# A change to a kernel

A Trainium2 kernel in raw Bass. Each change is traced through the code before it is run; then its result is given, and at the end why.

## The inputs

From the reference program:

~~~python
kernel_name = 'mk_xattn_seq_d4_seqx_r8_8b941d'
~~~

The reference program's inputs, by name, type and shape:

~~~text
x: float32 [8, 256, 256]
ctx_1024: float32 [8, 1601, 128]
pos_1xS: int32 [1, 256]
mask_BxS_ik0: int32 [8, 256]
mask_BxS2_bk0: bool [8, 1601]
L0_xattn_ln_in_w: float32 [256]
L0_xattn_ln_post_attn_w: float32 [256]
L0_xattn_ln_post_cross_w: float32 [256]
L0_xattn_v_qkv: float32 [256, 768]
L0_xattn_l_qkv: float32 [256, 768]
L0_xattn_v_dense: float32 [256, 256]
L0_xattn_l_dense: float32 [256, 256]
L0_xattn_cq_w: float32 [256, 128]
L0_xattn_ckv_w: float32 [128, 256]
L0_xattn_cdense_w: float32 [128, 256]
L0_xattn_v_gate: float32 [256, 688]
L0_xattn_v_up: float32 [256, 688]
L0_xattn_v_down: float32 [688, 256]
L0_xattn_l_gate: float32 [256, 688]
L0_xattn_l_up: float32 [256, 688]
L0_xattn_l_down: float32 [688, 256]
L1_xattn_ln_q_g: float32 [256]
L1_xattn_ln_q_b: float32 [256]
L1_xattn_Wq: float32 [256, 1024]
L1_xattn_Wkv: float32 [128, 2048]
L1_xattn_Wo: float32 [1024, 256]
L1_xattn_attn_gate: float32 [1]
L1_xattn_ln_ff_g: float32 [256]
L1_xattn_ln_ff_b: float32 [256]
L1_xattn_W1: float32 [256, 1024]
L1_xattn_W2: float32 [1024, 256]
L1_xattn_ff_gate: float32 [1]
L2_xattn_W_mem: float32 [256, 128]
L2_xattn_W_gate: float32 [256, 512]
L2_xattn_b_gate: float32 [256]
L2_xattn_norm_w: float32 [256]
L3_xattn_W_mem: float32 [256, 128]
L3_xattn_W_gate: float32 [256, 512]
L3_xattn_b_gate: float32 [256]
L3_xattn_norm_w: float32 [256]
~~~

## The kernel

This version passes the check below. Parts that the changes do not touch are left out, as marked.

~~~python
import numpy as np
import concourse.bass as bass
from concourse import mybir
from contextlib import ExitStack
F32, F32R, BF16 = mybir.dt.float32, mybir.dt.float32r, mybir.dt.bfloat16
I32, U8 = mybir.dt.int32, mybir.dt.uint8
ACT, ALU, AX = mybir.ActivationFunctionType, mybir.AluOpType, mybir.AxisListType
P = 128
B, S, D = 8, 256, 256
DC = D // P
C = 128
NK = 1601
KT = -(-NK // P)
KLAST = NK - (KT - 1) * P
NKP = NK + NK % 2
MW = -(-NKP // 4)
NC = 4
KCH = [(i * (NKP // 8 * 2), NKP // 8 * 2 if i < NC - 1 else NKP - i * (NKP // 8 * 2)) for i in range(NC)]
# ... lines 19 to 25 left out
class Phase:
# ... lines 27 to 40 left out
    def sb(self, name, shape, dt=F32):
        return self.stack.enter_context(self.nc.sbuf_tensor(f"{self.name}_{name}", shape, dt))
    def banks(self, name, n, width=512):
        return [self.stack.enter_context(self.nc.psum_tensor(f"{self.name}_{name}{k}", [P, width], F32))
                for k in range(n)]
# ... lines 46 to 280 left out
    def batch(b, p, last=False):
# ... lines 282 to 298 left out
def self_attention(nc, c, q_d, k_d, v_d, out_d):
    with Phase(nc, "self") as ph:
# ... lines 301 to 308 left out
        av, rsum, out = ph.sb("av", [P, S]), ph.sb("rsum", [P, S]), ph.sb("out", [P, 2, S])
        max_ps, s0_ps, s1_ps, av_ps, sum_ps = (ph.banks(n, m) for n, m in (("max", 2), ("s0", 2), ("s1", 1), ("av", 1), ("sum", 1)))
        loaded, stored = ph.sems2("loaded"), ph.sems2("stored")
        kr_ready, qd_ready, qdr_ready, max_ready, maxed, diag_ready = (
# ... lines 313 to 316 left out
        with nc.Block() as block:
# ... lines 318 to 403 left out
            def _(pe):
                prime(pe, max_ready, s0_ready, s1_ready, av_ready, sum_ready)
                def maxima(u, heads):
                    b, p, g, n = u
                    if 0 in heads:
                        pe.wait_ge(kr_ready, b + 1 + PRIME)
                        pe.wait_ge(qdr_ready, n + 1 + PRIME)
                    for j in heads:
                        pe.wait_ge(maxed, n * 4 + j - 1 + PRIME)
                        for t in range(2):
                            o = max_ps[j % 2][:, t * S:(t + 1) * S]
                            nc.tensor.matmul(o, qd_r[:, j, t * P:(t + 1) * P], k_r[:, p, g // 2], start=True, stop=False)
                            last = nc.tensor.matmul(o, c["ident_b"][:], c["causal"][:, t], start=False, stop=True)
                        last.then_inc(max_ready, 1)
                def scores(u, t):
                    b, p, g, n = u
                    lo = t * P
                    for h in range(2):
                        if t == 0:
                            o = s0_ps[h][:].rearrange("p (h s) -> p h s", h=2)
                        else:
                            o = s1_ps[0][:, h * 2 * P:(h + 1) * 2 * P].rearrange("p (h s) -> p h s", h=2)
                        two = slice(2 * h, 2 * h + 2)
                        nc.tensor.matmul(o, k[:, p, g // 2, t * P:(t + 1) * P], qd[:, g % 2, two, lo:S], start=True, stop=False)
                        nc.tensor.matmul(o[:, :, 0:P], c["ident_b"][:],
                                         c["causal_tb"][:, t, lo:lo + P].unsqueeze(1).to_broadcast([P, 2, P]),
                                         start=False, stop=False)
                        last = nc.tensor.matmul(o, c["ones_r"][:], diag[:, g % 2, two, lo:S], start=False, stop=True)
                    last.then_inc(s1_ready if t else s0_ready, 1)
# ... lines 433 to 777 left out
def cross_attention_0(nc, src, c, q_d, out_d):
    with Phase(nc, "cross0") as ph:
# ... lines 780 to 785 left out
        partmax, negmax = ph.sb("partmax", [P, 2, 2, 2, NC]), ph.sb("negmax", [P, 2, 4])
        diag = ph.sb("diag", [P, 4, S], F32R)
        probs = ph.sb("probs", [P, 4, 4, S])
        av, ln_sum = ph.sb("av", [P, S]), ph.sb("ln_sum", [P, S])
        rsum, out = ph.sb("rsum", [P, S]), ph.sb("out", [P, 2, S])
        m_ps, s_ps, av_ps = ph.banks("m", 2, 1024), ph.banks("s", 3), ph.banks("av", 1)[0]
# ... lines 792 to 795 left out
        max_ready, maxed, negmax_ready, diag_ready, shift_ready, shifted = (
            ph.sem(n) for n in ("max_ready", "maxed", "negmax_ready", "diag_ready", "shift_ready", "shifted"))
        s_ready, probs_ready, probs_used, av_copied, sum_ready, rsum_ready, out_ready = (
            ph.sem(n) for n in ("s_ready", "probs_ready", "probs_used", "av_copied", "sum_ready", "rsum_ready", "out_ready"))
        NM = 4 * NC
        ROWS = (slice(0, 64), slice(64, P))
        K_PAIR = ((0, NKP // 8 * 2), (NKP // 8 * 4, (NKP - NKP // 8 * 4) // 2))
# ... lines 803 to 817 left out
        with nc.Block() as block:
# ... lines 819 to 877 left out
            def _(act):
# ... lines 879 to 888 left out
                def values(u, i):
                    b, p, g, n = u
                    act.wait_ge(vp_ready, b * 2 + i + 1 + PRIME)
                    if i == 0:
                        counted(act, probs_used, (b - 1) * NG * KT)
                    full = KT - 1 - 8 if i else 8
                    last = nc.scalar.activation(
                        v[:, p, 8 * i:8 * i + full, :, 0:CHD],
                        m_ps[V_SET[i]][:, 0:full * C].rearrange("p (t h d) -> p t h d", t=full, h=NH), ACT.Copy)
                    if i:
                        last = nc.scalar.activation(
                            v[0:KLAST, p, KT - 1, :, 0:CHD],
                            m_ps[V_SET[i]][0:KLAST, full * C:(full + 1) * C].rearrange("p (h d) -> p h d", h=NH), ACT.Copy)
                    last.then_inc(cv_ready, 1)
                def exponentials(of_tile, r):
# ... lines 904 to 909 left out
                    nc.scalar.activation(probs[0:w, buf, 2 * r:2 * r + 2],
                                         s_ps[bank(of_tile, r)][0:w].rearrange("p (h s) -> p h s", h=2),
                                         ACT.Exp, scale=CHD ** -0.5).then_inc(probs_ready, 1)
                def copy_av(u):
                    b, p, g, n = u
                    act.wait_ge(probs_used, (n + 1) * KT + PRIME)
                    act.wait_ge(out_ready, n + PRIME)
                    nc.scalar.activation(av[:], av_ps[:, 0:S], ACT.Copy).then_inc(av_copied, 1)
# ... lines 918 to 969 left out
            def _(dve):
                prime(dve, k_ready, maxed, negmax_ready, shifted)
                def k_half(u, i, h):
                    b, p, g, n = u
                    k0, w = K_PAIR[i]
                    dve.wait_ge(k_high_ready, n * 4 + 2 * i + h + 1 + PRIME)
                    nc.vector.scalar_tensor_tensor(ks[:, g, k0 + h * w:k0 + (h + 1) * w], m_ps[K_SET[i]][:, h * 512:h * 512 + w],
                                                   c["low"][:, 1:2], k_high[:, i, h, 0:w], ALU.mult, ALU.add).then_inc(k_ready, 1)
                def maxima(u, q):
                    b, p, g, n = u
                    (jt, i), w = divmod(q, NC), KCH[q % NC][1]
                    if q == 0:
                        dve.wait_ge(negmax_ready, n * 2 - 1 + PRIME)
                    dve.wait_ge(max_ready, n * NM + q + 1 + PRIME)
                    if q == 8:
                        dve.wait_ge(negmax_ready, n * 2 + PRIME)
                    nc.vector.tensor_reduce(partmax[:, :, jt // 2, jt % 2, i:i + 1], m_pair(M_SET[q], w), AX.X, ALU.max
                                            ).then_inc(maxed, 1)
                def negative_maxima(u, j):
                    b, p, g, n = u
                    dve.wait_ge(maxed, n * NM + 8 * j + 8 + PRIME)
# ... lines 991 to 993 left out
                def add_shift(u):
                    b, p, g, n = u
                    dve.wait_ge(shift_ready, n + 1 + PRIME)
                    nc.vector.tensor_tensor(qd[:, g].rearrange("p j s -> p (j s)"), m_ps[SHIFT_SET][:, 0:2 * S],
                                            qd[:, g].rearrange("p j s -> p (j s)"), ALU.add).then_inc(shifted, 1)
# ... lines 999 to 1035 left out
            def _(pe):
                prime(pe, kp_ready, vp_ready, max_ready, shift_ready, s_ready, probs_used, sum_ready)
                pe.wait_ge(w_ready, 32)
                def k_chunk(u, i, h):
                    b, p, g, n = u
                    k0, w = K_PAIR[i]
# ... lines 1042 to 1054 left out
                def maxima(u, q):
                    b, p, g, n = u
                    (jt, i), (k0, w) = divmod(q, NC), KCH[q % NC]
                    j, t = divmod(jt, 2)
                    if q == 0:
                        pe.wait_ge(k_ready, (n + 1) * 4 + PRIME)
                        pe.wait_ge(q_loaded[g % 2], (b * 2 + g // 2 + 1) * 64)
                    for r in range(2):
                        last = nc.tensor.matmul(m_ps[M_SET[q]][:, r * 512:r * 512 + w], qd[ROWS[r], g, j, t * P:(t + 1) * P],
                                                ks[ROWS[r], g, k0:k0 + w], start=True, stop=True)
                    last.then_inc(max_ready, 1)
# ... lines 1066 to 1072 left out
                def scores(of_tile):
                    (b, p, g, n), t = of_tile
                    w = width(t)
                    if t == 0:
                        pe.wait_ge(shifted, n + 1 + PRIME)
                    for r in range(2):
                        k = g * KT * 2 + 2 * t + r
                        pe.wait_ge(probs_ready, b * NG * KT * 2 + (k - 2 if k > 2 else (-1, 0, 0)[k]) + PRIME)
                        nc.tensor.matmul(s_ps[bank(of_tile, r)][0:w], ks[ROWS[r], g, t * P:t * P + w], qd[ROWS[r], g],
                                         start=True, stop=True).then_inc(s_ready, 1)
                def values(of_tile):
                    (b, p, g, n), t = of_tile
                    w = width(t)
                    pe.wait_ge(probs_ready, (n * KT + t + 1) * 2 + PRIME)
                    if t == 0:
                        pe.wait_ge(cv_ready, (b + 1) * 2 + PRIME)
                        pe.wait_ge(av_copied, n + PRIME)
                    for j in range(4):
                        last = nc.tensor.matmul(av_ps[32 * j:32 * j + 32, 0:S], v[0:w, p, t, 4 * g + j],
                                                probs[0:w, (g * KT + t) % 4, j], start=(t == 0), stop=(t == KT - 1))
                    last.then_inc(probs_used, 1)
                def max_item(nxt, after, q):
# ... lines 1095 to 1097 left out
                    if q == 4:
                        pe.wait_ge(maxed, done + 4 + PRIME)
# ... lines 1100 to 1109 left out
                    else:
                        pe.wait_ge(maxed, done + SAME_SET[q] + PRIME)
                    maxima(nxt, q)
                def max_after_item(nxt, after, q):
                    if q == 3:
                        pe.wait_ge(shifted, nxt[3] + 1 + PRIME)
                    else:
                        pe.wait_ge(maxed, (after[3] * NM + 2 if q == 2 else nxt[3] * NM + 15 + q) + PRIME)
                    maxima(after, q)
                def ahead(u):
# ... lines 1120 to 1129 left out
                    for q in range(NM):
                        if q < 2:
                            pe.wait_ge(cv_ready, q + 1 + PRIME)
                        else:
                            pe.wait_ge(maxed, SAME_SET[q] + PRIME)
                        maxima(u, q)
                    pe.wait_ge(maxed, NM + PRIME)
                    shift(u)
                    for q in range(4):
                        if q == 3:
                            pe.wait_ge(maxed, NM + 1 + PRIME)
                        else:
                            pe.wait_ge(shifted, 1 + PRIME)
                            pe.wait_ge(maxed, NM + q + PRIME)
# ... lines 1144 to 1147 left out
                def step(u, nxt):
                    b, p, g, n = u
                    after = nxt and following(nxt, NG)
                    for t in range(1, KT + 1):
# ... lines 1152 to 1156 left out
                        if nxt and t == shift_at:
                            pe.wait_ge(maxed, (after[3] * NM + 1 if after else (n + 1) * NM + 15) + PRIME)
# ... lines 1159 to 1161 left out
                        if after and t in k_at:
                            pe.wait_ge(maxed, (n + 1) * NM + (5 if k_at[t] == 0 else 11) + PRIME)
# ... lines 1164 to 1170 left out
                        if nxt and nxt[2] == 0 and t == v_at:
                            for i in range(2):
                                pe.wait_ge(maxed, (n + 1) * NM + 8 + i + PRIME)
# ... lines 1174 to 1178 left out
                    if after:
                        pe.wait_ge(maxed, after[3] * NM + 3 + PRIME)
                    elif nxt:
                        pe.wait_ge(maxed, (n + 2) * NM + PRIME)
                    else:
                        pe.wait_ge(ln_ready, n + PRIME)
                    nc.tensor.matmul(m_ps[SUM_SET][:, 0:S], c["sum8"][:], av[:], start=True, stop=True).then_inc(sum_ready, 1)
# ... lines 1186 to 1189 left out
def cross_attention_1(nc, src, c, masked_d, q_d, out_d):
    with Phase(nc, "cross1") as ph:
# ... lines 1192 to 1197 left out
        partmax, negmax = ph.sb("partmax", [P, 4, NC]), ph.sb("negmax", [P, 4])
        diag = ph.sb("diag", [P, 2, S], F32R)
        bias = ph.sb("bias", [P, 2, KT])
        NPB = 8
        probs, acc = ph.sb("probs", [P, NPB, 2, S]), ph.sb("acc", [P, 2, 2, S])
        ln_sum = ph.sb("ln_sum", [P, S])
        av, rsum, out = ph.sb("av", [P, S]), ph.sb("rsum", [P, S]), ph.sb("out", [P, 2, S])
        s_ps, r_ps, av_ps = ph.banks("s", 2, 1024), ph.banks("r", 3), ph.banks("av", 1)[0]
# ... lines 1206 to 1209 left out
        max_ready, maxed, negmax_ready, diag_ready, shift_ready, shifted = (
            ph.sem(n) for n in ("max_ready", "maxed", "negmax_ready", "diag_ready", "shift_ready", "shifted"))
        s_ready, probs_ready, probs_used, added, av_copied, sum_ready, rsum_ready, out_ready = (
            ph.sem(n) for n in ("s_ready", "probs_ready", "probs_used", "added", "av_copied", "sum_ready", "rsum_ready", "out_ready"))
        NM = 4 * NC
        EARLY = 2 * PRIME
        ROWS = (slice(0, 64), slice(64, P))
        SETS = [range(t, min(t + 2, KT)) for t in range(0, KT, 2)]
        NS = len(SETS)
# ... lines 1219 to 1235 left out
        with nc.Block() as block:
# ... lines 1237 to 1266 left out
            def _(pool):
# ... lines 1268 to 1272 left out
                def add(u, t):
                    b, p, g, n = u
                    w = width(t)
                    pool.wait_ge(probs_ready, n * KT + t + 1 + PRIME)
                    if t == 1:
                        pool.wait_ge(sum_ready, n - 1 + PRIME)
                    else:
                        pool.wait_ge(added, n * (KT - 1) + t - 1 + EARLY)
                    slot = g * KT + t
                    left = probs[:, (slot - 1) % NPB] if t == 1 else acc[0:w, g % 2]
                    nc.gpsimd.tensor_tensor(acc[0:w, g % 2], left, probs[0:w, slot % NPB], ALU.add).then_inc(added, 1)
                def result(u):
# ... lines 1285 to 1288 left out
                    nc.gpsimd.tensor_tensor(out[:, g % 2], av[:], rsum[:], ALU.mult).then_inc(out_ready, 1)
# ... lines 1290 to 1305 left out
            def _(act):
                act.preload_act_table_set(EXP_LN)
                prime(act, kh_ready, v_ready, probs_ready, av_copied, ln_ready, rsum_ready)
                def k_high(u, i):
                    b, p, g, n = u
                    k0, w = KCH[i]
                    act.wait_ge(kp_ready, n * NC + i + 1 + PRIME)
                    counted(act, s_ready, (n - 2) * NS + SETS_READ[i])
                    nc.scalar.activation(k_hi[:, g % 2, k0:k0 + w], r_ps[K_BANK[i]][:, 0:w], ACT.Copy).then_inc(kh_ready, 1)
# ... lines 1315 to 1322 left out
                def exponential(u, t):
                    b, p, g, n = u
                    w, number, s = width(t), n * KT + t, t // 2
                    if t == 0 and g == 0:
                        act.wait_ge(bias_ready, b + 1)
                    act.wait_ge(s_ready, n * NS + s + 1 + PRIME)
                    act.wait_ge(probs_used, number - NPB + 1 + EARLY)
                    act.wait_ge(added, n * (KT - 1) + (t - NPB + 1 if t < NPB else max(t - NPB, 1)) + EARLY)
                    src_ = s_ps[(g * NS + s) % 2][0:w].rearrange("p (h x) -> p h x", h=2)[:, :, t % 2 * S:t % 2 * S + S]
                    nc.scalar.activation(probs[0:w, (g * KT + t) % NPB], src_, ACT.Exp,
                                         scale=XHD ** -0.5, bias=bias[0:w, p, t:t + 1]).then_inc(probs_ready, 1)
                def copy_av(u):
                    b, p, g, n = u
                    act.wait_ge(probs_used, (n + 1) * KT + EARLY)
                    act.wait_ge(out_ready, n + PRIME)
                    nc.scalar.activation(av[:], av_ps[:, 0:S], ACT.Copy).then_inc(av_copied, 1)
# ... lines 1339 to 1355 left out
                def slot(u, nxt, s):
# ... lines 1357 to 1364 left out
                    elif nxt:
                        for t in SETS[0]:
                            exponential(nxt, t)
                    if after and s in k_at:
                        k_high(after, k_at[s])
                    if s < NS - 1:
                        for hb, t, j in made:
                            v_tile(hb, t, V_BANK[j])
                    if s == NS - 1:
                        copy_av(u)
                def step(u, nxt):
                    for s in range(1, NS):
# ... lines 1377 to 1385 left out
            def _(dve):
                prime(dve, k_ready, qh_ready, maxed, negmax_ready, diag_ready, shifted)
                def queries(u):
                    b, p, g, n = u
                    if g == 0:
                        counted(dve, probs_ready, (b - 1) * NP * KT)
                        nc.vector.tensor_scalar(bias[:, p], c["key_bias"][:, b, :], 1.0, None, ALU.mult).then_inc(bias_ready, 1)
                    dve.wait_ge(q_loaded[g % 2], (b * (NP // 2) + g // 2 + 1) * 16)
                    counted(dve, s_ready, (n - 1) * NS)
                    dve.wait_ge(q_ready, n - 1 + PRIME)
                    nc.vector.tensor_copy(q_hi[:, g % 2], qp[:, g % 2]).then_inc(qh_ready, 1)
                def k_low(u, i):
                    b, p, g, n = u
                    k0, w = KCH[i]
                    dve.wait_ge(kh_ready, n * NC + i + 1 + PRIME)
                    nc.vector.tensor_tensor(k_lo[:, g % 2, k0:k0 + w], r_ps[K_BANK[i]][:, 0:w],
                                            k_hi[:, g % 2, k0:k0 + w], ALU.subtract).then_inc(k_ready, 1)
                def maxima(u, q):
                    b, p, g, n = u
                    i, th = divmod(q, 4)
                    m = th % 2 * 2 + th // 2
                    if q == 0:
                        dve.wait_ge(negmax_ready, n + PRIME)
                    dve.wait_ge(max_ready, n * NM + q + 1 + PRIME)
                    nc.vector.tensor_reduce(partmax[:, m, i:i + 1], r_ps[MAX_BANK[q]][:, 0:KCH[i][1]], AX.X, ALU.max
                                            ).then_inc(maxed, 1)
                def diagonals(u):
                    b, p, g, n = u
                    dve.wait_ge(maxed, (n + 1) * NM + PRIME)
                    dve.wait_ge(diag_ready, n + PRIME)
                    nc.vector.tensor_reduce(negmax[:], partmax[:], AX.X, ALU.max, negate=True).then_inc(negmax_ready, 1)
# ... lines 1417 to 1425 left out
                def ahead(u):
                    second = following(u, NP)
                    queries(u)
                    for i in range(NC):
                        k_low(u, i)
                    for q in range(NM):
                        maxima(u, q)
# ... lines 1433 to 1435 left out
                    for i in range(NC):
                        k_low(second, i)
                def step(u, nxt):
# ... lines 1439 to 1442 left out
                    for q in range(0, 12):
                        maxima(nxt, q)
                    if after:
                        k_low(after, 0)
                    for q in range(12, 16):
                        maxima(nxt, q)
# ... lines 1449 to 1458 left out
            def _(pe):
                prime(pe, kp_ready, vp_ready, max_ready, shift_ready, s_ready, probs_used, probs_used, sum_ready)
                pe.wait_ge(w_ready, 32)
                def k_chunk(u, i):
                    b, p, g, n = u
                    k0, w = KCH[i]
                    if i == 0:
                        pe.wait_ge(loaded[p], half(b, p) * 32 + 32)
                    nc.tensor.matmul(r_ps[K_BANK[i]][:, 0:w], wk[:, g], cm[:, p, k0:k0 + w], start=True, stop=True
# ... lines 1468 to 1474 left out
                def maxima(u, q):
                    b, p, g, n = u
                    (i, th), (k0, w) = divmod(q, 4), KCH[q // 4]
                    t, h = divmod(th, 2)
                    if q % 4 == 0:
                        pe.wait_ge(kh_ready, n * NC + i + 1 + PRIME)
                    if q == 0:
                        pe.wait_ge(qh_ready, n + 1 + PRIME)
                    nc.tensor.matmul(r_ps[MAX_BANK[q]][:, 0:w], q_hi[ROWS[h], g % 2, t * P:(t + 1) * P],
                                     k_hi[ROWS[h], g % 2, k0:k0 + w], start=True, stop=True).then_inc(max_ready, 1)
# ... lines 1485 to 1491 left out
                def scores(u, s):
                    b, p, g, n = u
                    x = g % 2
                    pe.wait_ge(probs_ready, n * KT + (2 * s - 2 if s else -1) + PRIME)
                    if s == 0:
                        pe.wait_ge(shifted, n + 1 + PRIME)
                        pe.wait_ge(q_ready, n + 1 + PRIME)
                        pe.wait_ge(k_ready, (n + 1) * NC + PRIME)
                    for t in SETS[s]:
                        w, keys = width(t), slice(t * P, t * P + width(t))
                        o = [s_ps[(g * NS + s) % 2][0:w, h * 512 + t % 2 * S:h * 512 + t % 2 * S + S] for h in range(2)]
                        for h in range(2):
                            nc.tensor.matmul(o[h], k_hi[ROWS[h], x, keys], q_hi[ROWS[h], x], start=True, stop=False)
                        for h in range(2):
                            nc.tensor.matmul(o[h], k_hi[ROWS[h], x, keys], q_lo[ROWS[h], x], start=False, stop=False)
                        for h in range(2):
                            nc.tensor.matmul(o[h], k_lo[ROWS[h], x, keys], q_hi[ROWS[h], x], start=False, stop=False)
                        for h in range(2):
                            last = nc.tensor.matmul(o[h], c["ones_r"][ROWS[h], 0:w], shf[ROWS[h], x], start=False, stop=True)
                    last.then_inc(s_ready, 1)
                def values(u, s):
                    b, p, g, n = u
                    for t in SETS[s]:
                        w = width(t)
                        pe.wait_ge(probs_ready, n * KT + t + 1 + PRIME)
                        if t == 0:
                            pe.wait_ge(v_ready, (b * 2 + g // 4 + 1) * KT + PRIME)
                            pe.wait_ge(av_copied, n + PRIME)
                        for h in range(2):
                            d0 = g % 4 * P + h * XHD
                            last = nc.tensor.matmul(av_ps[h * XHD:(h + 1) * XHD, 0:S], v[0:w, g // 4, t, d0:d0 + XHD],
                                                    probs[0:w, (g * KT + t) % NPB, h], start=(t == 0), stop=(t == KT - 1))
                        last.then_inc(probs_used, 1)
                def sums(u):
                    b, p, g, n = u
                    pe.wait_ge(added, (n + 1) * (KT - 1) + EARLY)
                    for h in range(2):
                        last = nc.tensor.matmul(r_ps[SUM_BANK][h * XHD:(h + 1) * XHD, 0:S], c["ones"][:, 0:XHD], acc[:, g % 2, h],
                                                start=True, stop=True)
                    last.then_inc(sum_ready, 1)
                def ahead(u):
                    second = following(u, NP)
                    for i in range(NC):
# ... lines 1535 to 1544 left out
                    for q in range(NM):
                        if q > 2:
                            pe.wait_ge(maxed, MAX_FREED[q] + PRIME)
                        maxima(u, q)
                    pe.wait_ge(maxed, NM + PRIME)
                    shift(u)
                    for i in range(NC):
                        if i == 1:
                            pe.wait_ge(shifted, 1 + PRIME)
                        if i == 3:
                            pe.wait_ge(k_ready, NC + 1 + PRIME)
                        k_chunk(second, i)
                    scores(u, 0)
                MAX_FREED = {3: 1, 4: 3, 5: 4, 6: 2, 7: 5, 8: 7, 9: 8, 10: 6, 11: 9, 12: 11, 13: 12, 14: 10, 15: 13}
                def max_pair(u, nxt, j, before):
                    n = nxt[3]
                    for q in (2 * j, 2 * j + 1):
                        if q == 0:
                            pe.wait_ge(k_ready, n * NC + 3 + PRIME)
# ... lines 1564 to 1569 left out
                        elif q == 2:
                            pe.wait_ge(k_ready, n * NC + 4 + PRIME)
                        else:
                            pe.wait_ge(maxed, n * NM + MAX_FREED[q] + PRIME)
# ... lines 1574 to 1577 left out
                        if q == 14 and following(nxt, NP):
                            pe.wait_ge(k_ready, (n + 1) * NC + 1 + PRIME)
                        maxima(nxt, q)
                def value_item(u, nxt, hb, t, j):
                    if j < 2:
                        pe.wait_ge(maxed, nxt[3] * NM + (6, 15)[j] + PRIME)
                    elif j == 3:
                        pe.wait_ge(shifted, nxt[3] + 1 + PRIME)
                    elif following(nxt, NP):
                        pe.wait_ge(k_ready, (nxt[3] + 1) * NC + 3 + PRIME)
                    v_tile(hb, t, V_BANK[j])
                def key_item(u, after, i):
                    n = after[3] - 1
                    if i < 3:
                        pe.wait_ge(maxed, n * NM + (10, 14, 16)[i] + PRIME)
# ... lines 1593 to 1595 left out
                def slot(u, nxt, s, before):
# ... lines 1597 to 1599 left out
                    if s == NS - 1:
                        for hb, t, j in value_tiles(u, s):
                            value_item(u, nxt, hb, t, j)
                    if s + 1 < NS:
                        scores(u, s + 1)
                    elif nxt:
                        scores(nxt, 0)
                    if nxt and s < 4:
                        max_pair(u, nxt, 2 * s + 1, before)
                    if nxt and s == 5:
                        if after:
                            pe.wait_ge(k_ready, after[3] * NC + 2 + PRIME)
# ... lines 1612 to 1614 left out
                    if s < NS - 1:
                        for hb, t, j in value_tiles(u, s):
                            value_item(u, nxt, hb, t, j)
                    values(u, s)
                    if s == 0 and before:
                        if nxt:
                            pe.wait_ge(maxed, nxt[3] * NM + 2 + PRIME)
                        sums(before)
                def step(u, nxt):
                    for s in range(1, NS):
# ... lines 1625 to 1633 left out
def feed_forward(nc, src, c, name, x_d, normed_d, w_in, w_out, out_d, silu, gate=None, w_proj=None, proj_d=None,
# ... lines 1635 to 1637 left out
    with Phase(nc, name) as ph:
# ... lines 1639 to 1647 left out
        in_ps, out_ps, pr_ps = ph.banks("in", 4), ph.banks("out", 2), ph.banks("pr", 1)
# ... lines 1649 to 1655 left out
        with nc.Block() as block:
# ... lines 1657 to 1734 left out
            def _(dve):
# ... lines 1736 to 1759 left out
                def step(u, nxt):
# ... lines 1761 to 1770 left out
                    if gate is not None:
                        nc.vector.scalar_tensor_tensor(out[:, p], src_, gate, x[:, p], ALU.mult, ALU.add).then_inc(out_ready, 1)
                    else:
                        nc.vector.tensor_tensor(out[:, p], src_, x[:, p], ALU.add).then_inc(out_ready, 1)
# ... lines 1775 to 1814 left out
                        pe.wait_ge(pr_copied, b + PRIME)
                        for k in range(DC):
                            last = nc.tensor.matmul(pr_ps[0][:, 0:S], wp[:, k], out[:, p, k], start=(k == 0), stop=(k == DC - 1))
                        last.then_inc(pr_ready, 1)
                units(pe, 1, hidden, step)
def memory_layers(nc, src, c, q_d, x_d, out_d):
# ... lines 1821 to 1827 stand in the diff
        ct, cn = ph.sb("ct", [P, 4, NKP]), ph.sb("cn", [P, 4, KT, C])
        ct_r = ph.sb("ct_r", [P, 4, NKP], F32R)
        q2, q2_r = ph.sb("q2", [P, 4, S]), ph.sb("q2_r", [P, 2, S], F32R)
        q3, q3_r = ph.sb("q3", [P, 4, S]), ph.sb("q3_r", [P, 4, S], F32R)
        x5, x6 = ph.sb("x5", [P, 4, DC, S]), ph.sb("x6", [P, 4, DC, S])
        wm, wg = ph.sb("wm", [P, 2, D]), ph.sb("wg", [P, 2, 2 * DC, D])
# ... lines 1834 to 1846 stand in the diff
        rounded, max_ready, maxed, negmax_ready, diag_ready = (
            ph.sem(n) for n in ("rounded", "max_ready", "maxed", "negmax_ready", "diag_ready"))
        s_ready, probs_ready, probs_used, added, av_copied = (
            ph.sem(n) for n in ("s_ready", "probs_ready", "probs_used", "added", "av_copied"))
        sum_ready, ln_ready, rsum_ready, mem_ready, mcp_ready, mc_ready, gp_ready, e_ready = (
            ph.sem(n) for n in ("sum_ready", "ln_ready", "rsum_ready", "mem_ready", "mcp_ready", "mc_ready", "gp_ready", "e_ready"))
# ... lines 1853 to 1859 left out
        def wait(eng, sem, n):
            if n > 0:
                eng.wait_ge(sem, n)
# ... lines 1863 to 1866 left out
        with nc.Block() as block:
            @block.sync
            def _(sp):
                def load_keys(b):
                    if b >= 4:
                        wait(sp, probs_used, (AT[3, b - 4] + 1) * NS)
                    sp.dma_start(ct[:, b % 4], src["ctx_t"][b]).then_inc(keys_loaded[b % 4], 16)
                    sp.dma_start(q2[:, b % 4], q_d[b]).then_inc(keys_loaded[b % 4], 16)
                def load_values(b):
                    if b >= 4:
                        wait(sp, f_ready, AT[2, b - 4] + 1)
                    sp.dma_start(cn[:, b % 4], src["ctx_n"][b]).then_inc(values_loaded[b % 4], 16)
# ... lines 1879 to 1899 left out
            def _(pool):
                def add(j, s):
                    n, w = j * NS + s, width(SLOTS[s][-1])
                    m = len(SLOTS[s])
                    pool.wait_ge(probs_ready, n + 1)
                    if s == 1:
# ... lines 1906 to 1913 stand in the diff
                    wait(pool, mcp_ready, j - 1)
                    nc.gpsimd.tensor_tensor(mem[:, j % 2], av[:], rsum[:], ALU.mult).then_inc(mem_ready, 1)
                def fuse(j):
                    layer, b = ORDER[j]
                    x = x5 if layer == 2 else x6
                    pool.wait_ge(g_ready, j + 1)
# ... lines 1920 to 1922 left out
                    wait(pool, out_ready, j - 1)
                    pool.wait_ge(values_loaded[b % 4], 32 * (b // 4 + 1))
                    nc.gpsimd.tensor_tensor(f[:, j % 2], gm[:], x[:, b % 4], ALU.add).then_inc(f_ready, 1)
                    pool.wait_ge(f_ready, j + 1)
                    wait(pool, var_ready, j)
                    nc.gpsimd.tensor_tensor(sq[:], f[:, j % 2], f[:, j % 2], ALU.mult).then_inc(sq_ready, 1)
                for j in range(NI + 3):
                    a, h1, h2 = item(j), item(j - 1), item(j - 2)
                    if a is not None:
                        add(a, 1)
                    if h1 is not None:
# ... lines 1934 to 1945 stand in the diff
                act.wait_ge(b_ready, 2)
                def round_keys(j):
                    layer, b = ORDER[j]
                    act.wait_ge(keys_loaded[b % 4], 32 * (b // 4 + 1))
                    if b >= 4:
                        wait(act, max_ready, (AT[3, b - 4] + 1) * NM)
                    wait(act, max_ready, (j - 1) * NM)
                    nc.scalar.activation(q2_r[:, j % 2], q2[:, b % 4], ACT.Copy)
                    nc.scalar.activation(ct_r[:, b % 4], ct[:, b % 4], ACT.Copy).then_inc(rounded, 1)
# ... lines 1955 to 1966 stand in the diff
                    wait(act, mem_ready, j)
                    nc.scalar.activation(av[:], av_ps[:, 0:S], ACT.Copy).then_inc(av_copied, 1)
                def inverse_sum(j):
                    act.wait_ge(sum_ready, j + 1)
                    nc.scalar.activation(ln_sum[:], g1_ps[:, 0:S], ACT.Ln).then_inc(ln_ready, 1)
                    act.wait_ge(ln_ready, j + 1)
                    wait(act, mem_ready, j)
                    nc.scalar.activation(rsum[:], ln_sum[:], ACT.Exp, scale=-1.0).then_inc(rsum_ready, 1)
                def inverse_root(j):
# ... lines 1976 to 1978 left out
                    wait(act, out_ready, j)
                    nc.scalar.activation(rs[:], ln_var[:], ACT.Exp, scale=-0.5).then_inc(rs_ready, 1)
                def copy_context(j):
                    act.wait_ge(mcp_ready, j + 1)
                    wait(act, gp_ready, j - 1)
                    wait(act, gm_ready, j - 1)
                    nc.scalar.activation(mc[:, j % 2], g0_ps[:].rearrange("p (m s) -> p m s", m=DC), ACT.Copy).then_inc(mc_ready, 1)
                def gate(j):
                    act.wait_ge(gp_ready, j + 1)
                    wait(act, e1_ready, j)
                    for m in range(DC):
                        last = nc.scalar.activation(e[:, m], g1_ps[:, m * S:(m + 1) * S], ACT.Exp, scale=-1.0,
                                                    bias=neg_b[:, ORDER[j][0] - 2, m:m + 1])
                    last.then_inc(e_ready, 1)
                def copy_query(j):
                    b = ORDER[j][1]
                    act.wait_ge(pr_ready, projected(j))
                    if b >= 4:
                        wait(act, s_ready, (AT[3, b - 4] + 1) * NS)
                    nc.scalar.activation(q3_r[:, b % 4], g1_ps[:, 0:S], ACT.Copy)
                    nc.scalar.activation(q3[:, b % 4], g1_ps[:, 0:S], ACT.Copy).then_inc(pr_copied, 1)
                round_keys(0)
                for j in range(NI + 3):
# ... lines 2002 to 2031 stand in the diff
                    nc.vector.tensor_scalar(neg_b[:, k], c[layers[k] + "_bgate"][:], -1.0, None, ALU.mult).then_inc(b_ready, 1)
                def maxima(j, m):
# ... lines 2034 to 2040 stand in the diff
                    wait(dve, diag_ready, j)
                    nc.vector.tensor_reduce(negmax[:], partmax[:], AX.X, ALU.max, negate=True).then_inc(negmax_ready, 1)
                    dve.wait_ge(negmax_ready, j + 1)
                    wait(dve, s_ready, (j - 1) * NS)
                    for m in range(2):
# ... lines 2046 to 2048 left out
                def result(j):
# ... lines 2050 to 2052 left out
                    if layer == 2:
                        if b >= 4:
                            wait(dve, f_ready, AT[3, b - 4] + 1)
                        o = x6[:, b % 4]
                    else:
                        n = finished(j) - 1
                        wait(dve, stored[n % 2], n // 2 * 16)
# ... lines 2060 to 2064 left out
                def sigmoid(j):
                    dve.wait_ge(e_ready, j + 1)
                    wait(dve, g_ready, j)
                    nc.vector.tensor_scalar(e1[:], e[:], BIG, 1.0, ALU.min, ALU.add).then_inc(e1_ready, 1)
                    dve.wait_ge(e1_ready, j + 1)
                    wait(dve, gm_ready, j)
                    nc.vector.reciprocal(g[:], e1[:]).then_inc(g_ready, 1)
                for m in range(NM):
                    maxima(0, m)
                diagonals(0)
                for j in range(NI + 3):
# ... lines 2076 to 2080 left out
                    if n is not None:
                        for m in range(NM):
                            maxima(n, m)
                        diagonals(n)
            @block.tensor
            def _(pe):
                def maxima(j, m):
                    layer, b = ORDER[j]
                    k0, w = KCH[m % NC]
                    if m == 0:
# ... lines 2091 to 2115 stand in the diff
                    if s == 0:
                        pe.wait_ge(values_loaded[b % 4], 32 * (b // 4 + 1))
# ... lines 2118 to 2130 stand in the diff
                    pe.wait_ge(mem_ready, j + 1)
                    wait(pe, lnv_ready, j - 1)
                    for m in range(DC):
                        last = nc.tensor.matmul(g0_ps[:, m * S:(m + 1) * S], wm[:, k, m * P:(m + 1) * P], mem[:, j % 2],
                                                start=True, stop=True)
                    last.then_inc(mcp_ready, 1)
                def gate(j, m):
                    layer, b = ORDER[j]
                    x = x5 if layer == 2 else x6
                    if m == 0:
                        pe.wait_ge(ln_ready, j + 1)
                        wait(pe, pr_copied, projected(j - 2))
# ... lines 2143 to 2147 left out
                    for k in range(2 * DC):
                        rhs = x[:, b % 4, k] if k < DC else mc[:, j % 2, k - DC]
                        last = nc.tensor.matmul(g1_ps[:, m * S:(m + 1) * S], wg[:, layer - 2, k, m * P:(m + 1) * P], rhs,
# ... lines 2151 to 2159 left out
                def project(j):
# ... lines 2161 to 2163 left out
                    for k in range(DC):
                        last = nc.tensor.matmul(g1_ps[:, 0:S], wp[:, k], x6[:, b % 4, k], start=(k == 0), stop=(k == DC - 1))
                    last.then_inc(pr_ready, 1)
                for m in range(NM):
                    maxima(0, m)
                scores(0, 0)
                pe.wait_ge(w_ready, 5 * 16)
                for j in range(NI + 3):
                    a, n, h1, h2, h3 = item(j), item(j + 1), item(j - 1), item(j - 2), item(j - 3)
                    if a is not None:
                        scores(a, 1)
# ... lines 2175 to 2226 stand in the diff
        return nc.dram_tensor("d_" + name, shape, dt, kind="Internal").ap()
    with ExitStack() as ctx:
        def keep(name, shape, dt=F32):
            return ctx.enter_context(nc.sbuf_tensor("c_" + name, shape, dt))
        c = {"ident": keep("ident", [P, P]), "ones": keep("ones", [P, P]), "rot": keep("rot", [P, P]),
             "headmask": keep("headmask", [P, P // SHD]), "causal_t": keep("causal_t", [P, 2, S]),
# ... lines 2233 to 2277 left out
def _inputs(inputs):
# ... lines 2279 to 2328 left out
    a["c_ident"], a["c_ones"] = eye, np.ones((P, P), f32)
# ... lines 2330 to 2374 left out
~~~

## The check

Each version is built for the chip and then run in the instruction-level simulator with its race detector on. The run must end, and the outputs must be finite and agree with the reference within bounds. A version can fail by a data race, a semaphore race, a deadlock, NaN or inf, wrong values, a read of memory that it has not written, or a refusal by the build. The simulator fills memory that was never written with NaN and refuses most reads of bytes that still belong to an earlier tile.

## Change 1, to the kernel above

~~~diff
--- before.py
+++ after.py
@@ -1821,7 +1821,7 @@
     ORDER = [(2, b) for b in range(4)] + [(3, b) for b in range(4)] + [(2, b) for b in range(4, B)] + [(3, b) for b in range(4, B)]
     NI = len(ORDER)
     AT = {item: j for j, item in enumerate(ORDER)}
-    SLOTS = [range(t, min(t + 2, KT)) for t in range(0, KT, 2)]
+    SLOTS = [range(t, min(t + 4, KT)) for t in range(0, KT, 4)]
     NS = len(SLOTS)
     NM = 2 * NC
     with Phase(nc, "mem") as ph:
@@ -1834,13 +1834,13 @@
         wp, neg_b = ph.sb("wp", [P, DC, C]), ph.sb("neg_b", [P, 2, DC])
         partmax, negmax = ph.sb("partmax", [P, 2, NC]), ph.sb("negmax", [P, 2])
         diag = ph.sb("diag", [P, 2, S], F32R)
-        probs, acc = ph.sb("probs", [P, 4, 2, S]), ph.sb("acc", [P, 2, 2, S])
+        probs, acc = ph.sb("probs", [P, 2, 4, S]), ph.sb("acc", [P, 2, 4, S])
         av, ln_sum, rsum = (ph.sb(n, [P, S]) for n in ("av", "ln_sum", "rsum"))
         mem, mc = ph.sb("mem", [P, 2, S]), ph.sb("mc", [P, 2, DC, S])
         e, e1, g, gm = (ph.sb(n, [P, DC, S]) for n in ("e", "e1", "g", "gm"))
         f, sq = ph.sb("f", [P, 2, DC, S]), ph.sb("sq", [P, DC, S])
         ln_var, rs, out = ph.sb("ln_var", [P, S]), ph.sb("rs", [P, S]), ph.sb("out", [P, 2, DC, S])
-        s_ps, max_ps, av_ps = ph.banks("s", 3), ph.banks("max", 2), ph.banks("av", 1)[0]
+        s_ps, max_ps, av_ps = ph.banks("s", 2, 1024), ph.banks("max", 1)[0], ph.banks("av", 1)[0]
         g0_ps, g1_ps = ph.banks("g0", 1)[0], ph.banks("g1", 1)[0]
         keys_loaded, values_loaded = ([ph.sem(f"{n}{k}") for k in range(4)] for n in ("keys_loaded", "values_loaded"))
         w_ready, b_ready, stored = ph.sem("w_ready"), ph.sem("b_ready"), ph.sems2("stored")
@@ -1906,8 +1906,8 @@
                         wait(pool, sum_ready, j - 1)
                     else:
                         pool.wait_ge(added, j * (NS - 1) + s - 1)
-                    left = probs[:, (n - 1) % 4] if s == 1 else acc[0:w, j % 2, 0:m]
-                    nc.gpsimd.tensor_tensor(acc[0:w, j % 2, 0:m], left, probs[0:w, n % 4, 0:m], ALU.add).then_inc(added, 1)
+                    left = probs[:, (n - 1) % 2] if s == 1 else acc[0:w, j % 2, 0:m]
+                    nc.gpsimd.tensor_tensor(acc[0:w, j % 2, 0:m], left, probs[0:w, n % 2, 0:m], ALU.add).then_inc(added, 1)
                 def context(j):
                     pool.wait_ge(rsum_ready, j + 1)
                     pool.wait_ge(av_copied, j + 1)
@@ -1934,12 +1934,10 @@
                         context(h1)
                     if a is not None:
                         add(a, 2)
-                        add(a, 3)
                     if h2 is not None:
                         fuse(h2)
                     if a is not None:
-                        for s in range(4, NS):
-                            add(a, s)
+                        add(a, 3)
             @block.scalar
             def _(act):
                 act.preload_act_table_set(EXP_LN)
@@ -1955,12 +1953,12 @@
                 def exponential(j, s):
                     n, m, w = j * NS + s, len(SLOTS[s]), width(SLOTS[s][-1])
                     act.wait_ge(s_ready, n + 1)
-                    wait(act, probs_used, n - 3)
-                    if s >= 4:
-                        act.wait_ge(added, j * (NS - 1) + max(s - 4, 1))
+                    wait(act, probs_used, n - 1)
+                    if s >= 2:
+                        act.wait_ge(added, j * (NS - 1) + max(s - 2, 1))
                     elif j:
-                        act.wait_ge(added, (j - 1) * (NS - 1) + s + 3)
-                    nc.scalar.activation(probs[0:w, n % 4, 0:m], s_ps[n % 3][0:w, 0:m * S].rearrange("p (t s) -> p t s", t=m),
+                        act.wait_ge(added, (j - 1) * (NS - 1) + s + 2)
+                    nc.scalar.activation(probs[0:w, n % 2, 0:m], s_ps[n % 2][0:w, 0:m * S].rearrange("p (t s) -> p t s", t=m),
                                          ACT.Exp, scale=D ** -0.5).then_inc(probs_ready, 1)
                 def copy_av(j):
                     act.wait_ge(probs_used, (j + 1) * NS)
@@ -2002,30 +2000,26 @@
                     a, n, h1, h3 = item(j), item(j + 1), item(j - 1), item(j - 3)
                     if h1 is not None:
                         copy_av(h1)
-                    if a is not None:
-                        exponential(a, 0)
                     if h3 is not None:
                         inverse_root(h3)
                     if a is not None:
-                        exponential(a, 1)
+                        exponential(a, 0)
                     if h1 is not None:
                         inverse_sum(h1)
                     if n is not None and ORDER[n][0] == 2:
                         round_keys(n)
                     if a is not None:
-                        exponential(a, 2)
-                        exponential(a, 3)
+                        exponential(a, 1)
                     if h1 is not None:
                         copy_context(h1)
                     if h3 is not None and ORDER[h3][0] == 2:
                         copy_query(h3)
                     if a is not None:
-                        exponential(a, 4)
-                        exponential(a, 5)
+                        exponential(a, 2)
                     if h1 is not None:
                         gate(h1)
                     if a is not None:
-                        exponential(a, 6)
+                        exponential(a, 3)
             @block.vector
             def _(dve):
                 for k in range(2):
@@ -2034,7 +2028,7 @@
                     if m == 0:
                         wait(dve, negmax_ready, j)
                     dve.wait_ge(max_ready, j * NM + m + 1)
-                    nc.vector.tensor_reduce(partmax[:, m // NC, m % NC:m % NC + 1], max_ps[m % 2][:, 0:KCH[m % NC][1]], AX.X, ALU.max
+                    nc.vector.tensor_reduce(partmax[:, m // NC, m % NC:m % NC + 1], max_ps[:, 0:KCH[m % NC][1]], AX.X, ALU.max
                                             ).then_inc(maxed, 1)
                 def diagonals(j):
                     dve.wait_ge(maxed, (j + 1) * NM)
@@ -2091,25 +2085,25 @@
                         pe.wait_ge(rounded, projected(j))
                         if layer == 3:
                             pe.wait_ge(pr_copied, projected(AT[2, b]))
-                    wait(pe, maxed, j * NM + m - 1)
+                    wait(pe, maxed, j * NM + m)
                     q_r = q2_r[:, j % 2] if layer == 2 else q3_r[:, b % 4]
-                    nc.tensor.matmul(max_ps[m % 2][:, 0:w], q_r[:, m // NC * P:(m // NC + 1) * P], ct_r[:, b % 4, k0:k0 + w],
+                    nc.tensor.matmul(max_ps[:, 0:w], q_r[:, m // NC * P:(m // NC + 1) * P], ct_r[:, b % 4, k0:k0 + w],
                                      start=True, stop=True).then_inc(max_ready, 1)
                 def scores(j, s):
                     layer, b = ORDER[j]
                     q = q2[:, b % 4] if layer == 2 else q3[:, b % 4]
                     n = j * NS + s
-                    wait(pe, probs_ready, n - 2)
+                    wait(pe, probs_ready, n - 1)
                     if s == 0:
                         pe.wait_ge(keys_loaded[b % 4], 32 * (b // 4 + 1))
                         pe.wait_ge(diag_ready, j + 1)
                     for k, t in enumerate(SLOTS[s]):
                         w = width(t)
-                        o = s_ps[n % 3][0:w, k * S:(k + 1) * S]
+                        o = s_ps[n % 2][0:w, k * S:(k + 1) * S]
                         nc.tensor.matmul(o, ct[:, b % 4, t * P:t * P + w], q, start=True, stop=False)
                         last = nc.tensor.matmul(o, c["ones_r"][:, 0:w], diag[:, j % 2], start=False, stop=True)
                     last.then_inc(s_ready, 1)
-                def values(j, s):
+                def values(j, nxt, s):
                     b = ORDER[j][1]
                     n = j * NS + s
                     pe.wait_ge(probs_ready, n + 1)
@@ -2118,13 +2112,15 @@
                         wait(pe, av_copied, j)
                     for k, t in enumerate(SLOTS[s]):
                         w = width(t)
-                        last = nc.tensor.matmul(av_ps[:, 0:S], cn[0:w, b % 4, t], probs[0:w, n % 4, k], start=(t == 0), stop=(t == KT - 1))
+                        last = nc.tensor.matmul(av_ps[:, 0:S], cn[0:w, b % 4, t], probs[0:w, n % 2, k], start=(t == 0), stop=(t == KT - 1))
+                        if nxt is not None and k in (1, 3):
+                            maxima(nxt, 2 * s + k // 2)
                     last.then_inc(probs_used, 1)
                 def sums(j):
                     pe.wait_ge(added, (j + 1) * (NS - 1))
                     wait(pe, e_ready, j)
-                    for k in range(2):
-                        last = nc.tensor.matmul(g1_ps[:, 0:S], c["ones"][:], acc[:, j % 2, k], start=(k == 0), stop=(k == 1))
+                    for k in range(4):
+                        last = nc.tensor.matmul(g1_ps[:, 0:S], c["ones"][:], acc[:, j % 2, k], start=(k == 0), stop=(k == 3))
                     last.then_inc(sum_ready, 1)
                 def context(j):
                     k = ORDER[j][0] - 2
@@ -2175,52 +2171,30 @@
                     if h1 is not None:
                         sums(h1)
                     if a is not None:
-                        values(a, 0)
-                        scores(a, 2)
-                        values(a, 1)
-                        scores(a, 3)
+                        values(a, n, 0)
                     if h1 is not None:
                         context(h1)
+                    if a is not None:
+                        scores(a, 2)
                     if h3 is not None and ORDER[h3][0] == 2:
                         project(h3)
                     if a is not None:
-                        values(a, 2)
-                    if n is not None:
-                        maxima(n, 0)
-                    if a is not None:
-                        scores(a, 4)
-                    if n is not None:
-                        maxima(n, 1)
+                        values(a, n, 1)
                     if h1 is not None:
                         gate(h1, 0)
                     if a is not None:
-                        values(a, 3)
-                    if n is not None:
-                        maxima(n, 2)
-                    if a is not None:
-                        scores(a, 5)
-                    if n is not None:
-                        maxima(n, 3)
+                        scores(a, 3)
+                        values(a, n, 2)
                     if h1 is not None:
                         gate(h1, 1)
-                    if a is not None:
-                        values(a, 4)
-                    if n is not None:
-                        maxima(n, 4)
-                    if a is not None:
-                        scores(a, 6)
-                    if n is not None:
-                        maxima(n, 5)
-                    if a is not None:
-                        values(a, 5)
                     if n is not None:
                         maxima(n, 6)
-                        maxima(n, 7)
+                    if a is not None:
+                        values(a, n, 3)
                     if h2 is not None:
                         variance(h2)
-                    if a is not None:
-                        values(a, 6)
                     if n is not None:
+                        maxima(n, 7)
                         scores(n, 0)
 def build(nc, src, out):
     def scratch(name, shape, dt=F32):
~~~

### Trace

1. The diff, in order.
 - `SLOTS` goes from groups of 2 tiles to groups of 4. With KT = 13 they are [0..3], [4..7], [8..11], [12], so NS goes from 7 to 4. NM stays 8.
 - `probs` becomes [P,2,4,S], `acc` [P,2,4,S]. `s_ps` becomes 2 tensors of 1024 fp32, `max_ps` one bank.
 - Pool `add`: slot index n % 2, and calls for s = 1, 2, 3.
 - ACT `exponential`: waits on `probs_used`, `added`; `probs` and `s_ps` both by n % 2. The loop has four exponentials, with `exponential(a, 0)` after `inverse_root(h3)`.
 - DVE `maxima`: reads the single `max_ps`.
 - PE `maxima`: waits `maxed` at j * NM + m. PE `scores`: waits `probs_ready` at n - 1. PE `values` takes `nxt` and issues `maxima(nxt, 2 * s + k // 2)` after k = 1 and 3. `sums` runs over four parts.
 - PE loop: reordered, with `maxima(n, 6)` and `maxima(n, 7)` left on their own, and `project(h3)` after `values(a, n, 0)`.

2. Space. PSUM: `s` 2 × 4 KiB = 4 banks, plus max, av, g0, g1 = 8 banks, which is all of them. SBUF: only `acc` grows, by 4 KiB. The printed tensors of the phase add to about 164 KiB of roughly 208 KiB, and the constants are only partly printed. Nothing points to a shortage.

3. `s_ps` reuse. Does a score overwrite a bank still being read? `scores` for n writes `s_ps[n % 2]`, last read by the exponential of n-2, which brings `probs_ready` to n-1. `wait(pe, probs_ready, n - 1)` is exact. Each output `k * S:(k + 1) * S` is 256 fp32, inside one bank. Each two-matmul group ends before the next `start=True` clears the bits of that bank, as the Trainium skill's PSUM page requires.

4. `probs` reuse. Slot n overwrites n-2. The values of n-2 give `probs_used` = n-1, matching `wait(act, probs_used, n - 1)`. Pool makes 3 adds per item. For s = 2 and 3 the waits are j*3+1 and j*3+1; slot 0 is read by add 1, and slot 1 also by add 1. For s = 0 and 1 the slots to clear are 2 and 3 of item j-1, read by adds 2 and 3; the waits are (j-1)*3+2 and (j-1)*3+3. All exact.

5. `acc`. Add 1 covers w = 128, m = 4, with `left` = the whole of slot 0, so all four parts are written before `sums` reads them. Add 3 has m = 1 and the last tile's width, and touches part 0 only. Adds 2 and 3 each wait for the one before through `added`. The buffer j % 2 is held by `wait(pool, sum_ready, j - 1)`. `sums` waits for (j+1)*3. This closes.

6. `max_ps` with one bank. PE matmul m of item j waits for `maxed` at j*8+m, that is, for every earlier reduction. DVE waits for `max_ready` at j*8+m+1. Write and read alternate, so there is no bank conflict.

7. Maxima order. In `values(a, n, 0)`: k = 1 gives m = 0, k = 3 gives m = 1. Slot 1 gives 2, 3; slot 2 gives 4, 5; slot 3 has only k = 0 and gives none. Then 6 comes before `values(a, n, 3)` and 7 after `variance`. The order 0..7 agrees with DVE. `last` still names the values matmul when `then_inc(probs_used, 1)` is attached, so the increment belongs to that matmul; the `maxima` instructions have their own.

8. First trip, j = 0. PE issues `scores(0, 1)`, then values slot 0 with k = 0, 1, then `maxima(1, 0)`. At m == 0 it waits `pe.wait_ge(rounded, projected(j))`. ACT does `exponential(0, 0)` (its `s_ready` of 1 came before the loop) and then `round_keys(1)`, which waits for nothing that PE still owes: (j-1)*NM = 0. `rounded` reaches 2 and PE goes on. `exponential(0, 2)` needs `probs_used` 1 and `added` 1, both available. Trip 0 runs.

9. The other wait at m == 0 is `if layer == 3: pe.wait_ge(pr_copied, projected(AT[2, b]))`. When is the next item first of layer 3? ORDER puts (2,0)..(2,3) at 0..3 and (3,0) at 4. So in trip j = 3, a = 3, n = 4, h3 = 0. `maxima(4, 0)` has b = 0, AT[2, 0] = 0 and waits `pr_copied` ≥ `projected(0)`.
 The definition of `projected` is left out, but its uses fix its value. `round_keys(0)` makes `rounded` 1 and `maxima(0, 0)` waits for `projected(0)` of it. `copy_query(0)` waits for `pr_ready` at `projected(0)`, and the first `project` raises it by 1. The first layer-2 item must therefore count as 1 for those reads to be ordered.

10. Who raises `pr_copied` to 1? `copy_query(h3)` on ACT, first called with h3 = 0 in trip 3, where it waits `act.wait_ge(pr_ready, projected(j))`. `pr_ready` is raised only by PE's `project(j)`, first called as `project(h3)` with h3 = 0, also in trip 3. No earlier trip has an h3.

11. PE order in trip 3 after the change: `scores(3, 1)`; `sums(2)`; `values(3, 4, 0)`, which contains `maxima(4, 0)` after k = 1; `context(2)`; `scores(3, 2)`; then `if h3 is not None and ORDER[h3][0] == 2: project(h3)`. The wait on `pr_copied` ≥ 1 thus sits in front of the only instruction that can lead to that increment. Before the change, `project(h3)` came before `maxima(n, 0)`, so the order was sound.

12. Can PE pass the wait? The wait is a standing item in PE's own instruction stream. The tensor-engine page of the Trainium skill lets only weight loads move ahead and keeps matmuls in program order. The projection's matmuls cannot start before it. ACT stops no later than `copy_query(0)`, and DVE waits for `max_ready` of 33. Nothing breaks the circle.

13. The remaining places. `gate`, `variance` and `context` keep their relative order, and the left-out DVE lines ahead of its maxima are not judged. `q3_r` is indeed written by `copy_query`, so the blocked wait guards a true dependence and the circle is in the data flow itself.

14. Weighing. The slot, bank and count changes all close. The fault is the early `maxima(nxt, 0)` inside `values`, placed before `project(h3)`. It is met on every schedule in trip 3, if nothing in the left-out lines stops the run earlier, and no data race or wrong value comes ahead of it in the printed lines. The forecast is a hang: PE waits for `pr_copied`, ACT waits for `pr_ready`, and PE holds the projection behind its own wait.

Verdict before the run: it deadlocks (chance of passing: 3 in 100).

### Result

The version deadlocked.

~~~text
DeadlockException: Deadlock detected!
simulate(): machine quiescent with 13 timeline(s) still parked — deadlock:
  Core 0: ACT waits for PE, PE waits for ACT.
  The program has branches, so an instruction said to be still to come may never run.
  Core 0: ACT is stuck at I-34102 (EventSemaphore, just before kernel.py:1983): mem_mcp_ready (Sem126) is 2 and must be >= 3. PE I-35496 (Matmult, kernel.py:2130) would add 1, but comes 7 instructions after I-35487, where PE is stuck; 13 more instructions would add to it.
  Core 0: PE is stuck at I-35487 (EventSemaphore, just before kernel.py:2090): mem_pr_copied (Sem140) is 0 and must be >= 1. ACT I-34106 (Activation, kernel.py:1997) would add 1, bu
~~~

## Trying a fix

Step 11 found it: PE stops inside `values(3, 4, 0)` on `mem_pr_copied`, 0 of 1. ACT's stop, `mem_mcp_ready` 2 of 3, is `copy_context(2)`, ahead of `copy_query(0)`. Both `context(h1)` and `project(h3)` must precede `values(a, n, 0)`. The message is cut off.

~~~diff
--- before.py
+++ after.py
@@ -2171,13 +2171,11 @@
                     if h1 is not None:
                         sums(h1)
-                    if a is not None:
-                        values(a, n, 0)
                     if h1 is not None:
                         context(h1)
-                    if a is not None:
-                        scores(a, 2)
                     if h3 is not None and ORDER[h3][0] == 2:
                         project(h3)
                     if a is not None:
+                        values(a, n, 0)
+                        scores(a, 2)
                         values(a, n, 1)
                     if h1 is not None:
~~~

`context(h1)` needs `sums(h1)` and, through Pool's `add(a, 1)`, only `exponential(a, 1)`, whose scores are already issued. ACT can then pass `copy_context` and `copy_query` before `exponential(a, 2)`, so `pr_copied` arrives. The order context, project, gate on the shared banks stays. The remaining risk is a left-out wait in `project` or DVE's loop; the earlier kernel's order suggests DVE does not hold its maxima for the current gate. A pass is likely. Chance of passing: 87 in 100.

The patched version passed the check.

The patched version passed, but it was not run on a chip. It cures the cycle by issue order and keeps maxima 0 to 5 inside `values`, with 6 and 7 still on their own; `values(a, n, 0)` now queues behind the `mem_ready` wait. "must precede `values(a, n, 0)`" is too strong: only the maxima inside it, `maxima(n, 0)` and with it `maxima(n, 1)`, must come later. "only `exponential(a, 1)`" omits `add`'s `sum_ready` wait, already met, and the wait `wait(pe, lnv_ready, j - 1)` in `context` itself. The start of DVE's loop and the waits of `project` are in left-out lines: the try inferred the DVE order from the earlier kernel's PE order, and only the pass bears it out.

## Why change 1 failed

The deciding rule comes from the code: a wait must not precede, on its own queue, the instruction its increment depends on, directly or through another engine's order. Before the change, `context(h1)` and `project(h3)` both stood ahead of `maxima(n, 0)`. The Trainium skill's tensor-engine page keeps matmuls in program order, letting only weight loads move ahead, so a chip would hang too (not run).

The trace in hindsight. The trace's forecast of a deadlock was right. Steps 9 to 11 decided it. Step 9 inferred the left-out `projected` from its uses; the message's "must be >= 1" confirms the value.

Step 14 is false in "ACT waits for `pr_ready`": ACT is stuck earlier, in `copy_context(2)`. The `pr_ready` circle is real but was not the one reached. Step 13 is false in "the circle is in the data flow itself": `maxima(4, 0)` needs the `q3_r` that `copy_query(0)` writes, but neither `project(0)` nor `context(2)` needs a result of `maxima(4, 0)`. Issue order closes both circles, PE's alone for the one through `pr_ready`, PE's and ACT's for the one reached, which is why reordering cures them. Step 11 is false in "the only instruction that can lead to that increment": `context(2)` stands behind the same wait, and ACT needs it before it can reach `copy_query(0)`. Step 12's bound "no later than `copy_query(0)`" holds.

The pass of the patched version supports the closings of steps 3 to 6 in the simulator only.

To carry over. When a software-pipelined change moves the next item's work earlier on a queue, trace its guarded waits at each trip where one first takes effect (here, where the layer changes), and check that every instruction of that queue that a wait's increment depends on, directly or through another engine's order, is issued before the wait.
